# A change to a kernel

A Trainium2 kernel in Tile for eight cores. Each change is traced through the code before it is run; then its result is given, and at the end why.

## The inputs

From the reference program:

~~~python
kernel_name = 'mk_adaln_ffn_d1_seqx_r2_4e4282'
~~~

The reference program's inputs, by name, type and shape, before any split over the cores:

~~~text
x: bfloat16 [8, 512, 512]
cond_256: bfloat16 [8, 128]
L0_cond_q_right: bfloat16 [4, 128]
L0_cond_spectral_gate: bfloat16 [1, 1, 1, 128]
L0_ffn_gate_w: bfloat16 [8, 512]
L0_ffn_w1: bfloat16 [8, 512, 512]
L0_ffn_w2: bfloat16 [8, 512, 512]
~~~

## The kernel

This version passes the check below.

~~~python
import numpy as np
import ml_dtypes
from concourse import mybir, bass
import concourse.tile as tile
from concourse.libnrt import PhysicalAddress, logical_to_physical_core_id, get_dma_mask_from_physical
AF = mybir.ActivationFunctionType
ALU = mybir.AluOpType
AX = mybir.AxisListType
BF = mybir.dt.bfloat16
F32 = mybir.dt.float32
def input_shard_spec():
    ax = ("core_a", "core_b", "hbm")
    return {"x": (ax, None, None), "L0_ffn_w1": (ax, None, None), "L0_ffn_w2": (ax, None, None)}
def _consts():
    p = np.arange(128)
    perm = np.zeros((128, 45), np.float32)
    Lt = [[(0, 1), (1, -1), (2, -1), (3, -1)], [(1, 1), (0, 1), (3, -1), (2, 1)],
          [(2, 1), (3, 1), (0, 1), (1, -1)], [(3, 1), (2, -1), (1, 1), (0, 1)]]
    Rt = [[(0, 1), (1, 1), (2, 1), (3, 1)], [(1, -1), (0, 1), (3, -1), (2, 1)],
          [(2, -1), (3, 1), (0, 1), (1, -1)], [(3, -1), (2, -1), (1, 1), (0, 1)]]
    for i in range(4):
        for k in range(4):
            q, s = Lt[i][k]
            perm[q, i * 4 + k] = s
    for k in range(4):
        for j in range(4):
            q, s = Rt[k][j]
            perm[8 + q, 16 + j * 4 + k] = s
    perm[12, 32] = 1
    for r in range(8):
        perm[r, 33 + r] = 1
    for r in range(4):
        perm[8 + r, 41 + r] = 1
    ident = np.eye(128)
    U = (p[:, None] < p[None, :]).astype(np.float32)
    ones = np.ones((128, 128))
    iota = np.broadcast_to((np.arange(64) - 128.0).reshape(1, 4, 1, 16), (128, 4, 8, 16)).reshape(128, 512)
    gmask = (p[:, None] // 16 == np.arange(8)[None, :]).astype(np.float32)
    e8 = np.arange(8)
    th = np.where(e8[None, :] < e8[:, None], 0.0, np.where(e8[None, :] > e8[:, None], 1.2e-38, 3e38))
    th = np.broadcast_to(th.astype(np.float32).reshape(1, 64), (128, 64))
    ca = np.concatenate([ident, perm], 1).astype(ml_dtypes.bfloat16)
    cb = np.concatenate([U, ones, U - 1, iota, gmask], 1).astype(ml_dtypes.bfloat16)
    sel = (p[:, None] % 16 == p[None, :] % 16).astype(np.float32)
    o = np.arange(2)
    kk = (p[:, None] // 16) * 2 + o[None, :] + 1
    steps = np.concatenate([kk * (16.0 ** -i) for i in range(1, 7)], 1)
    rk8 = np.broadcast_to(-(np.arange(8) + 1.0).reshape(1, 8), (128, 8))
    iqf = -128.0 + 16 * np.arange(4)[None, :] + p[:, None] % 16
    cf = np.concatenate([th, sel, gmask, steps, rk8, iqf, -193 - iqf], 1).astype(np.float32)
    return ca, cb, cf
def kernel(tc, ins, outs):
    nc = tc.nc
    out = outs[0]
    can, cbn, cfn = _consts()
    cad = nc.inline_tensor(np.ascontiguousarray(can), name="cad")
    cbd = nc.inline_tensor(np.ascontiguousarray(cbn), name="cbd")
    cfd = nc.inline_tensor(np.ascontiguousarray(cfn), name="cfd")
    x, w1, w2 = ins["x"], ins["L0_ffn_w1"], ins["L0_ffn_w2"]
    V, A, P, T = nc.vector, nc.scalar, nc.gpsimd, nc.tensor
    with tc.sbuf_pool(name="sb", bufs=1) as sb, tc.sbuf_pool(name="rot", bufs=2) as rot2, \
            tc.psum_pool(name="tp", bufs=2) as ptp, tc.psum_pool(name="mm", bufs=4) as pmm, \
            tc.psum_pool(name="sm", bufs=2) as psm:
        xs = sb.tile([128, 4, 512], BF, name="xs")
        w1s = sb.tile([128, 4, 512], BF, name="w1s")
        w2s = sb.tile([128, 4, 512], BF, name="w2s")
        S = sb.tile([13, 128], BF, name="S")
        gw = sb.tile([8, 512], BF, name="gw")
        ca = sb.tile(list(can.shape), BF, name="ca")
        cb = sb.tile(list(cbn.shape), BF, name="cb")
        cf = sb.tile(list(cfn.shape), F32, name="cf")
        eps = sb.tile([128, 1], F32, name="eps")
        mhalf = sb.tile([128, 2], F32, name="mhalf")
        P.memset(mhalf[:], -0.5)
        dum = sb.tile([128, 1], F32, name="dum")
        V.memset(eps[:], 1e-8)
        xv = x[0].rearrange("(t p) d -> p t d", p=128)
        A.dma_start(out=ca[:], in_=cad[:, :])
        A.dma_start(out=S[12:13, :], in_=ins["L0_cond_spectral_gate"][0, 0, :, :])
        A.activation(dum[:], eps[:], AF.Exp)
        P.dma_start(out=gw[:], in_=ins["L0_ffn_gate_w"][:, :])
        nc.sync.dma_start(out=xs[:, 0:2, :], in_=xv[:, 0:2, :])
        nc.sync.dma_start(out=S[0:8, :], in_=ins["cond_256"][:, :])
        nc.sync.dma_start(out=S[8:12, :], in_=ins["L0_cond_q_right"][:, :])
        nc.sync.dma_start(out=xs[:, 2:4, :], in_=xv[:, 2:4, :])
        nc.sync.dma_start(out=w1s[:], in_=w1[0].rearrange("(t p) d -> p t d", p=128))
        nc.sync.dma_start(out=cf[:], in_=cfd[:, :])
        nc.sync.dma_start(out=cb[:], in_=cbd[:, :])
        nc.sync.dma_start(out=w2s[:], in_=w2[0].rearrange("(t p) d -> p t d", p=128))
        ident, perm = ca[:, 0:128], ca[:, 128:173]
        U, ones, Um1 = (cb[:, k * 128:(k + 1) * 128] for k in range(3))
        iota, gmask = cb[:, 384:896], cb[:, 896:904]
        th, sel, gmf, steps, rk8 = cf[:, 0:64], cf[:, 64:192], cf[:, 192:200], cf[:, 200:212], cf[:, 212:220]
        iq = [cf[:, 220:224], cf[:, 224:228]]
        wu = sb.tile([128, 512], BF, name="wu")
        V.memset(wu[:], 0.0)
        wT1 = sb.tile([128, 4, 512], BF, name="wT1")
        wT2 = sb.tile([128, 4, 512], BF, name="wT2")
        w1r = sb.tile([128, 4, 512], BF, name="w1r")
        D = sb.tile([128, 4, 4, 128], BF, name="D")
        NG = (4, 3)
        iotar = sb.tile([128, 512], BF, name="iotar")
        xga = [sb.tile([128, 8, 4, NG[k], 16], BF, name=f"xga{k}") for k in range(2)]
        xgr = [sb.tile([128, 8, 4, NG[k], 16], BF, name=f"xgr{k}") for k in range(2)]
        Ra = sb.tile([128, 8, 4], F32, name="Ra")
        kpm = sb.tile([128, 8, 4], BF, name="kpm")
        Ka = sb.tile([128, 8, 4], BF, name="Ka")
        Yb = [sb.tile([128, NG[q // 2], 256], BF, name=f"Yb{q}") for q in range(4)]
        rec = [sb.tile([128, 8, 256], BF, name=f"rec{k}") for k in range(8)]
        ob = [sb.tile([128, 256], BF, name=f"ob{k}") for k in range(8)]
        def warm(n):
            w_ = pmm.tile([128, 512], F32, name="wps", tag="mm")
            for _ in range(n):
                T.matmul(w_[:], lhsT=wu[:, 0:128], rhs=wu[:], start=True, stop=True)
        def wtrans(src, dst, m, eng):
            ps = ptp.tile([128, 4, 2, 128], BF, name="ps", tag="tp")
            for u in range(2):
                for j in range(4):
                    T.transpose(ps[:, j, u, :], src[:, m + u, j * 128:(j + 1) * 128], ident)
            return lambda j2: eng(out=dst[:, j2 * 2:j2 * 2 + 2, m * 128:(m + 2) * 128], in_=ps[:, j2 * 2:j2 * 2 + 2, :, :].rearrange("p j u c -> p j (u c)"))
        ET = mybir.EngineType
        with tc.collective(replica_groups=[list(range(8))], shared_outs=[t[:] for t in xgr + [Ra, Ka] + Yb + rec], sems=16) as cc:
          with tc.manual_schedule(engines={ET.PE, ET.DVE, ET.Activation, ET.Pool}):
            warm(6)
            xT = sb.tile([128, 4, 512], BF, name="xT")
            def xtrans(t):
                ps = ptp.tile([128, 4, 128], BF, name="ps", tag="tp")
                for j in range(4):
                    T.transpose(ps[:, j, :], xs[:, t, j * 128:(j + 1) * 128], ident)
                A.copy(out=xT[:, :, t * 128:(t + 1) * 128], in_=ps[:])
            xtrans(0)
            pp = psm.tile([128, 45], F32, name="pp", tag="sm")
            T.matmul(pp[:], lhsT=S[:], rhs=perm[0:13, :], start=True, stop=True)
            gp = psm.tile([128, 4, 8], BF, name="gp", tag="sm")
            for i in range(4):
                T.transpose(gp[:, i, :], gw[:, i * 128:(i + 1) * 128], ident[0:8, 0:8])
            xtrans(1)
            xtrans(2)
            xtrans(3)
            warm(1)
            pr = sb.tile([128, 45], F32, name="pr")
            V.tensor_copy(out=pr[:], in_=pp[:])
            sq = sb.tile([128, 12], F32, name="sq")
            nn = sb.tile([128, 2], F32, name="nn")
            V.scalar_tensor_tensor(sq[:, 0:8], pr[:, 33:41], 1.0, pr[:, 33:41], op0=ALU.mult, op1=ALU.mult, accum_out=nn[:, 0:1])
            V.scalar_tensor_tensor(sq[:, 8:12], pr[:, 41:45], 1.0, pr[:, 41:45], op0=ALU.mult, op1=ALU.mult, accum_out=nn[:, 1:2])
            mp = sb.tile([128, 4, 4, 4], F32, name="mp")
            V.tensor_tensor(mp[:], pr[:, 0:16].rearrange("p (i k) -> p i k", i=4).unsqueeze(2).to_broadcast([128, 4, 4, 4]),
                            pr[:, 16:32].rearrange("p (j k) -> p j k", j=4).unsqueeze(1).to_broadcast([128, 4, 4, 4]), op=ALU.mult)
            gt = sb.tile([128, 4, 8], F32, name="gt")
            V.tensor_copy(out=gt[:], in_=gp[:])
            sn = sb.tile([128, 2], F32, name="sn")
            P.tensor_scalar(sn[:], nn[:], 1e-8, None, op0=ALU.add)
            rn = sb.tile([128, 2], F32, name="rn")
            P.tensor_tensor(rn[:], sn[:], mhalf[:], op=ALU.pow)
            M = sb.tile([128, 4, 4], F32, name="M")
            V.tensor_reduce(out=M[:], in_=mp[:], axis=AX.X, op=ALU.add)
            G = sb.tile([128, 4, 8], F32, name="G")
            gm = sb.tile([128, 4, 8, 4], F32, name="gm")
            V.tensor_tensor(gm[:], M[:].rearrange("p i j -> p j i").unsqueeze(2).to_broadcast([128, 4, 8, 4]),
                            gt[:].rearrange("p i e -> p e i").unsqueeze(1).to_broadcast([128, 4, 8, 4]), op=ALU.mult)
            V.tensor_reduce(out=G[:], in_=gm[:], axis=AX.X, op=ALU.add)
            sc = sb.tile([128, 1], F32, name="sc")
            V.scalar_tensor_tensor(sc[:], rn[:, 0:1], rn[:, 1:2], pr[:, 32:33], op0=ALU.mult, op1=ALU.mult)
            G3 = sb.tile([128, 4, 3, 8], BF, name="G3")
            V.tensor_scalar(G3[:, :, 0, :], G[:], sc[:], None, op0=ALU.mult)
            Ms = sb.tile([128, 4, 4], F32, name="Ms")
            V.tensor_scalar(Ms[:], M[:], sc[:], None, op0=ALU.mult)
            G1 = sb.tile([128, 4, 8], F32, name="G1")
            V.scalar_tensor_tensor(G1[:], G[:], sc[:], G3[:, :, 0, :], op0=ALU.mult, op1=ALU.subtract)
            V.tensor_copy(out=G3[:, :, 1, :], in_=G1[:])
            V.tensor_tensor(G3[:, :, 2, :], G1[:], G3[:, :, 1, :], op=ALU.subtract)
            for i in range(4):
                V.tensor_scalar(D[:, 0, i, :], ident, Ms[:, i, 0:1], None, op0=ALU.mult)
            for j in range(1, 4):
                P.tensor_tensor(D[:, j, :, :], ident.unsqueeze(1).to_broadcast([128, 4, 128]), Ms[:, :, j].unsqueeze(2).to_broadcast([128, 4, 128]), op=ALU.mult)
            P.tensor_scalar(iotar[:], iota, -1.0, -193.0, op0=ALU.mult, op1=ALU.add)
            w1a_ev = wtrans(w1s, wT1, 0, A.copy)
            w1a_ev(0)
            w1a_ev(1)
            lph = []
            for h in range(2):
                lp = psm.tile([128, 2, 24], F32, name="lp", tag="sm")
                lph.append(lp)
                for u in range(2):
                    for j in range(4):
                        T.matmul(lp[:, u, :], lhsT=xT[:, j, (2 * h + u) * 128:(2 * h + u + 1) * 128], rhs=G3[:, j, :, :].rearrange("p a e -> p (a e)"), start=(j == 0), stop=(j == 3))
            B2, E8 = [128, 2, 8], [128, 2, 8, 8]
            hv = range(2)
            def tl(nm, shape, dt=F32):
                return [sb.tile(shape, dt, name=f"{nm}{h}") for h in hv]
            lg, mx, dl, d2, bf, cx, cs, s9 = (tl(n, sh) for n, sh in (
                ("lg", B2), ("mx", [128, 2]), ("dl", B2), ("d2", E8), ("bf", E8), ("cx", E8), ("cs", B2), ("s9", [128, 2])))
            F4 = [128, 4, 8]
            ex, rk, pb, Q, am, asg = (sb.tile(F4, F32 if n != "asg" else BF, name=n) for n in ("ex", "rk", "pb", "Q", "am", "asg"))
            ri = sb.tile([128, 4], F32, name="ri")
            sm = sb.tile([128, 4], F32, name="smx")
            Rm = sb.tile([128, 8, 4], F32, name="Rm")
            O = sb.tile([128, 4, 4, 8, 16], BF, name="O")
            thv = th.rearrange("p (a b) -> p a b", a=8).unsqueeze(1).to_broadcast(E8)
            po, pmx = [None] * 2, tl("pmx", [128, 2, 8, 16], BF)
            def hs(h):
                return slice(2 * h, 2 * h + 2)
            def f_lg(h):
                V.tensor_reduce(out=lg[h][:], in_=lph[h][:].rearrange("p t (a e) -> p t e a", a=3), axis=AX.X, op=ALU.add)
            def f_mx(h):
                V.tensor_reduce(out=mx[h][:], in_=lg[h][:], axis=AX.X, op=ALU.max)
            def f_dl(h):
                V.tensor_tensor(dl[h][:], lg[h][:], mx[h][:].unsqueeze(2).to_broadcast(B2), op=ALU.subtract)
                A.activation(ex[:, hs(h), :], dl[h][:], AF.Exp)
            def f_d2(h):
                V.tensor_tensor(d2[h][:], lg[h][:].unsqueeze(2).to_broadcast(E8), lg[h][:].unsqueeze(3).to_broadcast(E8), op=ALU.subtract)
            def f_bf(h):
                V.tensor_tensor(bf[h][:], d2[h][:], thv, op=ALU.is_ge)
            def f_sm(h):
                V.tensor_reduce(out=sm[:, hs(h)], in_=ex[:, hs(h), :], axis=AX.X, op=ALU.add)
            def f_s9(h):
                V.tensor_scalar(s9[h][:], sm[:, hs(h)], 0.9, None, op0=ALU.mult)
            def f_cx(h):
                V.tensor_tensor(cx[h][:], bf[h][:], ex[:, hs(h), :].unsqueeze(2).to_broadcast(E8), op=ALU.mult)
            def f_cs(h):
                V.tensor_reduce(out=cs[h][:], in_=cx[h][:], axis=AX.X, op=ALU.add)
            def f_asg(h):
                V.tensor_tensor(asg[:, hs(h), :], cs[h][:], s9[h][:].unsqueeze(2).to_broadcast(B2), op=ALU.is_lt)
            def f_po(h):
                p_ = psm.tile([128, 2, 8], F32, name="po", tag="sm")
                po[h] = p_
                T.matmul(p_[:, 0, :], lhsT=U, rhs=asg[:, 2 * h, :], start=True, stop=True)
                T.matmul(p_[:, 1, :], lhsT=U, rhs=asg[:, 2 * h + 1, :], start=True, stop=False)
                T.matmul(p_[:, 1, :], lhsT=ones, rhs=asg[:, 2 * h, :], start=False, stop=True)
            def f_rk(h):
                V.tensor_reduce(out=rk[:, hs(h), :], in_=bf[h][:], axis=AX.X, op=ALU.add)
            def f_pmx(h):
                V.scalar_tensor_tensor(pmx[h][:].rearrange("p t e q -> p (t e) q"), asg[:, hs(h), :].rearrange("p t e -> p (t e)").unsqueeze(2).to_broadcast([128, 16, 16]), -128.0,
                                       po[h][:].rearrange("p t e -> p (t e)").unsqueeze(2).to_broadcast([128, 16, 16]), op0=ALU.mult, op1=ALU.add)
            def f_O(t, a, b):
                tab = (iotar[:] if t > 1 else iota).rearrange("p (g f) -> p g f", g=4)
                V.tensor_tensor(O[:, t, a:b, :, :].rearrange("p g e q -> p g (e q)"), tab[:, a:b, :],
                                pmx[t // 2][:, t % 2, :, :].rearrange("p e q -> p (e q)").unsqueeze(1).to_broadcast([128, b - a, 128]), op=ALU.is_equal)
            w1b_ev = wtrans(w1s, wT1, 2, A.copy)
            w1b_ev(0)
            for f, h in ((f_lg, 0), (f_lg, 1), (f_mx, 0), (f_d2, 0), (f_dl, 0), (f_mx, 1), (f_bf, 0), (f_dl, 1), (f_d2, 1), (f_cx, 0), (f_sm, 0)):
                f(h)
            w1b_ev(1)
            clock = [0]
            def run(*gens, events=()):
                events = events if isinstance(events, list) else list(events)
                for g_ in gens:
                    for dur, fn in g_:
                        while events and events[0][0] <= clock[0]:
                            events.pop(0)[1]()
                        fn()
                        clock[0] += dur
            psr = {}
            def rot_half(j, f):
                if j not in psr:
                    pr_ = pmm.tile([128, 512], F32, name="mmr", tag="mm")
                    psr[j] = pr_
                def mmf(i):
                    T.matmul(psr[j][:, f * 256:(f + 1) * 256], lhsT=D[:, j, i, :], rhs=wT1[:, i, f * 256:(f + 1) * 256], start=(i == 0), stop=(i == 3))
                for i in range(4):
                    yield 131, lambda i=i: mmf(i)
                if f == 1:
                    A.copy(out=w1r[:, j, :], in_=psr[j][:])
            def ev_po0():
                for f, h in ((f_bf, 1), (f_cs, 0), (f_s9, 0), (f_cx, 1), (f_asg, 0), (f_sm, 1), (f_cs, 1), (f_s9, 1)):
                    f(h)
                f_po(0)
            def ev_po1():
                f_rk(0)
                f_asg(1)
                V.reciprocal(ri[:], sm[:])
                f_rk(1)
                f_po(1)
                P.tensor_tensor(pb[:], ex[:], ri[:].unsqueeze(2).to_broadcast(F4), op=ALU.mult)
                P.tensor_scalar(am[:], asg[:], 1e9, -1e9, op0=ALU.mult, op1=ALU.add)
                f_pmx(0)
                V.scalar_tensor_tensor(Q[:], rk[:], 1.0, pb[:], op0=ALU.add, op1=ALU.subtract)
                V.tensor_tensor(Rm[:].rearrange("p e t -> p t e"), am[:], Q[:], op=ALU.subtract)
                cc.remote_dma_broadcast_einops(Ra[:], Rm[:], remote_sem=cc.sems[2], rearrange="R p S t -> S p R t")
                cc.wait_inc(cc.sems[2], 16, acquire=[Ra[:]])
                f_O(1, 0, 4)
                f_O(0, 0, 3)
                f_pmx(1)
                f_O(3, 0, 1)
            events = [(9500, ev_po0), (10400, ev_po1)]
            clock[0] = 7800
            run(*(rot_half(j, f) for j, f in ((0, 0), (1, 0), (2, 0), (0, 1), (1, 1), (3, 0), (2, 1), (3, 1))), events=events)
            def gmm(ps, lo, hi, t, a, b, j, first, last):
                T.matmul(ps[:, lo:hi, :, :], lhsT=xs[:, t, j * 128:(j + 1) * 128], rhs=O[:, t, a:b, :, :], start=first, stop=last)
            gps = {}
            def gather0a():
                for j in range(4):
                    gps[j] = pmm.tile([128, 4, 8, 16], F32, name="mmg", tag="mm")
                    yield 250, lambda j=j: gmm(gps[j], 0, 4, 1, 0, 4, j, True, False)
                    yield 190, lambda j=j: gmm(gps[j], 0, 3, 0, 0, 3, j, False, False)
            def gather0b(engs):
                for j in range(4):
                    yield 70, lambda j=j: gmm(gps[j], 3, 4, 3, 0, 1, j, False, True)
                    engs[j](out=xga[0][:, :, j, :, :].rearrange("c e g q -> c g e q"), in_=gps[j][:])
            def gather1(engs):
                for j in range(4):
                    ps = pmm.tile([128, 3, 8, 16], F32, name="mmg", tag="mm")
                    yield 190, lambda: gmm(ps, 0, 3, 2, 1, 4, j, True, False)
                    yield 190, lambda: gmm(ps, 0, 3, 3, 1, 4, j, False, True)
                    engs[j](out=xga[1][:, :, j, :, :].rearrange("c e g q -> c g e q"), in_=ps[:])
                gsend(1)
            def gsend(k):
                cc.remote_dma_broadcast_einops(xgr[k][:].rearrange("c s j g q -> c s (j g q)"), xga[k][:].rearrange("c s j g q -> c s (j g q)"), remote_sem=cc.sems[k], rearrange="R p S f -> S p R f")
                cc.wait_inc(cc.sems[k], 16, acquire=[xgr[k][:]])
            def w2t(m):
                def go():
                    ev = wtrans(w2s, wT2, m, A.copy)
                    ev(0)
                    ev(1)
                yield 500, go
            hT = [sb.tile([128, 4, NG[k], 8, 16], BF, name=f"hT{k}") for k in range(2)]
            def w1_half(k):
                for m in range(4):
                    ph = pmm.tile([128, 8, NG[k], 16], F32, name="mmh", tag="mm")
                    def mmf(j):
                        T.matmul(ph[:], lhsT=w1r[:, j, m * 128:(m + 1) * 128], rhs=xgr[k][:, :, j, :, :].rearrange("c s g q -> c s (g q)"), start=(j == 0), stop=(j == 3))
                    for j in range(4):
                        yield 66 * NG[k], lambda j=j: mmf(j)
                    A.activation(hT[k][:, m, :, :, :].rearrange("f g s q -> f s g q"), ph[:], AF.Gelu)
            def w2_piece(k, dq, engs):
                q = 2 * k + dq
                Ys = rot2.tile([128, NG[k], 256], BF, name=f"Ys{k}")
                for g2 in range(2):
                    ng_ = min(2, NG[k] - 2 * g2)
                    py = pmm.tile([128, 2, 256], F32, name="mmy", tag="mm")
                    def mmf(g1, f):
                        T.matmul(py[:, g1, :], lhsT=hT[k][:, f, g2 * 2 + g1, :, :].rearrange("f s q -> f (s q)"), rhs=wT2[:, f, dq * 256:(dq + 1) * 256], start=(f == 0), stop=(f == 3))
                    for g1 in range(ng_):
                        for f in range(4):
                            yield 131, lambda g1=g1, f=f: mmf(g1, f)
                    engs[g2](out=Ys[:, g2 * 2:g2 * 2 + ng_, :], in_=py[:, 0:ng_, :])
                cc.remote_dma_broadcast_einops(Yb[q][:], Ys[:], remote_sem=cc.sems[4 + q], rearrange="R (S p) g f -> S (R p) g f")
                cc.wait_inc(cc.sems[4 + q], 16, acquire=[Yb[q][:]])
            PT = sb.tile([128, 4, 4, 128], BF, name="PT")
            posS = sb.tile([128, 4, 128], BF, name="posS")
            srep = sb.tile([128, 4, 128], BF, name="srep")
            scr = sb.tile([128, 4, 8, 16], BF, name="scr")
            GR = ((0, 3), (0, 4), (1, 4), (0, 4))
            def posrep():
                ps = ptp.tile([128, 4, 128], BF, name="pst", tag="tp")
                def mmf():
                    for t in range(4):
                        T.transpose(ps[:, t, :], pmx[t // 2][:, t % 2, :, :].rearrange("p e q -> p (e q)"), ident)
                yield 300, mmf
                A.copy(out=posS[:], in_=ps[:])
            def f_pt0(h, g):
                t0 = 2 * h
                if (h, g) in ((0, 3), (1, 0)):
                    t0 += 1
                V.tensor_scalar(PT[:, t0:2 * h + 2, g, :], posS[:, t0:2 * h + 2, :], iq[h][:, g:g + 1], None, op0=ALU.is_equal)
            fills = [(h, g) for h in range(2) for g in range(4)]
            def sreps(h):
                hs_ = slice(2 * h, 2 * h + 2)
                V.tensor_tensor(scr[:, hs_, :, :], pb[:, hs_, :].unsqueeze(3).to_broadcast([128, 2, 8, 16]),
                                Ka[:].rearrange("p e t -> p t e")[:, hs_, :].unsqueeze(3).to_broadcast([128, 2, 8, 16]), op=ALU.mult)
                ps = ptp.tile([128, 2, 128], BF, name="psr", tag="tp")
                def mmf():
                    for u in range(2):
                        T.transpose(ps[:, u, :], scr[:, 2 * h + u, :, :].rearrange("p e q -> p (e q)"), ident)
                yield 140, mmf
                A.copy(out=srep[:, 2 * h:2 * h + 2, :], in_=ps[:])
                for t in (2 * h, 2 * h + 1):
                    a, b = GR[t]
                    V.tensor_tensor(PT[:, t, a:b, :], PT[:, t, a:b, :], srep[:, t, :].unsqueeze(1).to_broadcast([128, b - a, 128]), op=ALU.mult)
            def scatter(k, dq, u):
                q = 2 * k + dq
                t = 2 * k + u
                po2 = pmm.tile([128, 256], F32, name="mmo", tag="mm")
                if k == 0:
                    L = [(g, Yb[dq][:, g, :]) for g in range(3 + u)]
                else:
                    L = [(0, Yb[dq][:, 3, :])] * u + [(g, Yb[q][:, g - 1, :]) for g in range(1, 4)]
                def mmf():
                    for i, (g, yv) in enumerate(L):
                        T.matmul(po2[:], lhsT=PT[:, t, g, :], rhs=yv, start=(i == 0), stop=(i == len(L) - 1))
                yield 131 * len(L), mmf
                V.tensor_tensor(ob[2 * q + u][:], po2[:], xs[:, t, dq * 256:(dq + 1) * 256], op=ALU.add)
            def p2p(ks):
                for arm in tc.SwitchCoreId([mybir.EngineType.Pool], n=128):
                    me = arm.logical
                    r = me % 8
                    sphys = int(arm) % 128
                    dphys = logical_to_physical_core_id(me - r, arm.node_id_4) % 128
                    pa = PhysicalAddress.from_phys(dphys, node_id=arm.node_id_4)
                    if r != 0:
                        mask = get_dma_mask_from_physical(sphys, dphys)
                        for k in ks:
                            cc.remote_dma(rec[k][:, r, :], ob[k][:], remote_sem=cc.sems[8 + k], pid=pa.pnc, routing_id=pa.rid, dma_engine_mask=mask)
                    else:
                        n = sum(bin(get_dma_mask_from_physical(logical_to_physical_core_id(me + q, arm.node_id_4) % 128, sphys)).count('1') for q in range(1, 8))
                        for k in ks:
                            cc.wait_inc(cc.sems[8 + k], n, acquire=[rec[k][:]])
            sst = {}
            def ev_a0():
                Rf = Ra[:].rearrange("p s t -> p (s t)")
                gA = sb.tile([128, 8, 32], BF, name="gA")
                V.tensor_tensor(gA[:], Rf.unsqueeze(1).to_broadcast([128, 8, 32]), rk8.unsqueeze(2).to_broadcast([128, 8, 32]), op=ALU.is_ge)
                cA = sb.tile([128, 8], BF, name="cA")
                with nc.allow_low_precision(reason='integers up to 32'):
                    V.tensor_reduce(out=cA[:], in_=gA[:], axis=AX.X, op=ALU.add)
                sst["cA"] = cA
            def ev_a():
                Rf = Ra[:].rearrange("p s t -> p (s t)")
                tA = psm.tile([128, 8], F32, name="tA", tag="sm")
                T.matmul(tA[:], lhsT=ones, rhs=sst["cA"][:], start=True, stop=True)
                nA = sb.tile([128, 1], F32, name="nA")
                jA = sb.tile([128, 8], F32, name="jA")
                V.tensor_scalar(jA[:], tA[:], 511.5, 0.0, op0=ALU.is_lt, op1=ALU.add, accum_out=nA[:])
                rA = sb.tile([128, 1], F32, name="rA")
                V.tensor_scalar(rA[:], nA[:], 1.0, None, op0=ALU.add)
                Rk = sb.tile([128, 8, 32], F32, name="Rk")
                V.scalar_tensor_tensor(Rk[:], Rf.unsqueeze(1).to_broadcast([128, 8, 32]), rA[:], gmf.unsqueeze(2).to_broadcast([128, 8, 32]), op0=ALU.add, op1=ALU.mult)
                Ru = sb.tile([128, 32], F32, name="Ru")
                V.tensor_scalar(Ru[:], Rf, rA[:], None, op0=ALU.add)
                sst.update(Rk=Rk, Ru=Ru)
                sst["rp"] = ptp.tile([128, 256], F32, name="rp", tag="tp")
            def ev_rp():
                rp = sst["rp"]
                T.matmul(rp[:], lhsT=sel, rhs=sst["Rk"][:].rearrange("p a s -> p (a s)"), start=True, stop=True)
                base = sb.tile([128, 7], F32, name="base")
                V.memset(base[:, 0:1], 0.0)
                sst.update(Rr=rp, base=base, thr=steps[:, 0:2])
                counts(0)
            def counts(it):
                cnt = rot2.tile([128, 2], BF, name="cnt")
                junk = rot2.tile([128, 2, 256], BF, name="junk")
                for o in range(2):
                    V.tensor_scalar(junk[:, o, :], sst["Rr"][:], sst["thr"][:, o:o + 1], 0.0, op0=ALU.is_ge, op1=ALU.add, accum_out=cnt[:, o:o + 1])
                sst["cnt"] = cnt
                if it < 5:
                    pre = steps[:, 2:4]
                    if it:
                        pre = rot2.tile([128, 2], F32, name="pre")[:]
                        V.tensor_scalar(pre, steps[:, 2 * it + 2:2 * it + 4], sst["base"][:, it:it + 1], None, op0=ALU.add)
                    sst["pre"] = pre
                for _ in range(2):
                    if fills and it:
                        f_pt0(*fills.pop(0))
            def ev_level(it):
                base = sst["base"]
                tot = psm.tile([128, 2, 8], F32, name="tot", tag="sm")
                for o in range(2):
                    T.matmul(tot[:, o, :], lhsT=sst["cnt"][:, o:o + 1].to_broadcast([128, 128]), rhs=gmask, start=True, stop=True)
                nk = rot2.tile([128, 1], F32, name="nk")
                jk = rot2.tile([128, 16], F32, name="jk")
                V.tensor_scalar(jk[:], tot[:].rearrange("p o g -> p (o g)"), 511.5, 0.0, op0=ALU.is_ge, op1=ALU.add, accum_out=nk[:])
                if it < 5:
                    thr = rot2.tile([128, 2], F32, name="thr")
                    V.scalar_tensor_tensor(thr[:], nk[:].to_broadcast([128, 2]), 16.0 ** -(it + 1), sst["pre"], op0=ALU.mult, op1=ALU.add)
                    sst["thr"] = thr
                V.scalar_tensor_tensor(base[:, it + 1:it + 2], nk[:], 16.0 ** -(it + 1), base[:, it:it + 1], op0=ALU.mult, op1=ALU.add)
                if it < 5:
                    counts(it + 1)
                    return
                v = base[:, 6:7]
                gtk = sb.tile([128, 32], BF, name="gtk")
                ng = sb.tile([128, 1], BF, name="ng")
                V.tensor_scalar(gtk[:], sst["Ru"][:], v, 0.0, op0=ALU.is_gt, op1=ALU.add, accum_out=ng[:])
                eq = sb.tile([128, 32], BF, name="eq")
                V.tensor_scalar(eq[:], sst["Ru"][:], v, None, op0=ALU.is_equal)
                eqc = sb.tile([128, 32], BF, name="eqc")
                V.tensor_tensor_scan(eqc[:], ones[:, 0:32], eq[:], 0.0, op0=ALU.mult, op1=ALU.add)
                sst.update(gtk=gtk, ng=ng, eq=eq, eqc=eqc)
            def ev_keep():
                kp = psm.tile([128, 32], F32, name="kp", tag="sm")
                T.matmul(kp[:], lhsT=ones, rhs=sst["ng"][:].to_broadcast([128, 32]), start=True, stop=False)
                T.matmul(kp[:], lhsT=Um1, rhs=sst["eq"][:], start=False, stop=False)
                T.matmul(kp[:], lhsT=ones, rhs=sst["eqc"][:], start=False, stop=True)
                ek = sb.tile([128, 32], BF, name="ek")
                V.scalar_tensor_tensor(ek[:], kp[:], 511.5, sst["eq"][:], op0=ALU.is_lt, op1=ALU.mult)
                V.tensor_tensor(kpm[:].rearrange("p s t -> p (s t)"), sst["gtk"][:], ek[:], op=ALU.add)
                cc.remote_dma_broadcast_einops(Ka[:], kpm[:], remote_sem=cc.sems[3], rearrange="R p S t -> S p R t")
                cc.wait_inc(cc.sems[3], 16, acquire=[Ka[:]])
            def ev_run(*gens):
                run(*gens)
            T0 = 14100
            events = [(T0, ev_a), (T0 + 1300, ev_rp)]
            T1 = T0 + 2300
            events += [(T1 + 1560 * it, lambda it=it: ev_level(it)) for it in range(6)]
            T2 = T1 + 1560 * 5 + 1250
            events += [(T2, ev_keep)]
            clock[0] = 12200
            ev_a0()
            run(gather0a())
            f_O(2, 1, 4)
            run(gather0b((V.tensor_copy, A.copy, V.tensor_copy, A.copy)))
            gsend(0)
            f_O(3, 1, 4)
            run(w2t(0), gather1((A.copy,) * 4), posrep(), events=events)
            A.activation(dum[:], xga[1][:, 0, 3, 0, 0:1], AF.Gelu)
            run(w2t(2), w1_half(0), w2_piece(0, 0, (A.copy, A.copy)), w2_piece(0, 1, (A.copy, A.copy)), events=events)
            T3 = T2 + 2400
            events += [(T3, lambda: ev_run(sreps(0)))]
            run(w1_half(1), events=events)
            while events:
                events.pop(0)[1]()
            run(scatter(0, 0, 0), scatter(0, 0, 1))
            p2p((0, 1))
            run(scatter(0, 1, 0), scatter(0, 1, 1))
            p2p((2, 3))
            run(w2_piece(1, 0, (A.copy, V.tensor_copy)), sreps(1), w2_piece(1, 1, (A.copy, V.tensor_copy)))
            run(scatter(1, 0, 0), scatter(1, 0, 1))
            p2p((4, 5))
            run(scatter(1, 1, 0), scatter(1, 1, 1))
            p2p((6, 7))
        for arm in tc.SwitchCoreId([mybir.EngineType.SP], n=128):
            if arm.logical % 8 == 0:
                for k in range(8):
                    t, dq = 2 * (k // 4) + k % 2, (k // 2) % 2
                    nc.sync.dma_start(out=out[0, t * 128:(t + 1) * 128, dq * 256:(dq + 1) * 256], in_=ob[k][:])
                    nc.sync.dma_start(out=out[1:8, t * 128:(t + 1) * 128, dq * 256:(dq + 1) * 256].rearrange("r p d -> p r d"), in_=rec[k][:, 1:8, :])
~~~

## The check

Each version is built for the chip and then run in the instruction-level simulator with its race detector on. The run must end, and the outputs must be finite and agree with the reference within bounds. A version can fail by a data race, a semaphore race, a deadlock, NaN or inf, wrong values, a read of memory that it has not written, or a refusal by the build. The simulator fills memory that was never written with NaN and refuses most reads of bytes that still belong to an earlier tile. Tile gives a tile its slot at its first write; tiles of one tag take their slots in the order in which the code first writes them, while other ready work may be reordered; a deadlock over slots is found when the kernel is built.

## Change 1, to the kernel above

~~~diff
--- before.py
+++ after.py
@@ -289,25 +289,23 @@
             def gmm(ps, lo, hi, t, a, b, j, first, last):
                 T.matmul(ps[:, lo:hi, :, :], lhsT=xs[:, t, j * 128:(j + 1) * 128], rhs=O[:, t, a:b, :, :], start=first, stop=last)
             gps = {}
-            def gather0a():
+            def gsend(k, a):
+                cc.remote_dma_broadcast_einops(xgr[k][:, :, a:a + 2, :, :].rearrange("c s j g q -> c s (j g q)"), xga[k][:, :, a:a + 2, :, :].rearrange("c s j g q -> c s (j g q)"), remote_sem=cc.sems[k], rearrange="R p S f -> S p R f")
+                if a:
+                    cc.wait_inc(cc.sems[k], 32, acquire=[xgr[k][:]])
+            def gather(k, engs):
                 for j in range(4):
-                    gps[j] = pmm.tile([128, 4, 8, 16], F32, name="mmg", tag="mm")
-                    yield 250, lambda j=j: gmm(gps[j], 0, 4, 1, 0, 4, j, True, False)
-                    yield 190, lambda j=j: gmm(gps[j], 0, 3, 0, 0, 3, j, False, False)
-            def gather0b(engs):
-                for j in range(4):
-                    yield 70, lambda j=j: gmm(gps[j], 3, 4, 3, 0, 1, j, False, True)
-                    engs[j](out=xga[0][:, :, j, :, :].rearrange("c e g q -> c g e q"), in_=gps[j][:])
-            def gather1(engs):
-                for j in range(4):
-                    ps = pmm.tile([128, 3, 8, 16], F32, name="mmg", tag="mm")
-                    yield 190, lambda: gmm(ps, 0, 3, 2, 1, 4, j, True, False)
-                    yield 190, lambda: gmm(ps, 0, 3, 3, 1, 4, j, False, True)
-                    engs[j](out=xga[1][:, :, j, :, :].rearrange("c e g q -> c g e q"), in_=ps[:])
-                gsend(1)
-            def gsend(k):
-                cc.remote_dma_broadcast_einops(xgr[k][:].rearrange("c s j g q -> c s (j g q)"), xga[k][:].rearrange("c s j g q -> c s (j g q)"), remote_sem=cc.sems[k], rearrange="R p S f -> S p R f")
-                cc.wait_inc(cc.sems[k], 16, acquire=[xgr[k][:]])
+                    ps = pmm.tile([128, NG[k], 8, 16], F32, name="mmg", tag="mm")
+                    if k == 0:
+                        yield 250, lambda: gmm(ps, 0, 4, 1, 0, 4, j, True, False)
+                        yield 190, lambda: gmm(ps, 0, 3, 0, 0, 3, j, False, False)
+                        yield 70, lambda: gmm(ps, 3, 4, 3, 0, 1, j, False, True)
+                    else:
+                        yield 190, lambda: gmm(ps, 0, 3, 2, 1, 4, j, True, False)
+                        yield 190, lambda: gmm(ps, 0, 3, 3, 1, 4, j, False, True)
+                    engs[j](out=xga[k][:, :, j, :, :].rearrange("c e g q -> c g e q"), in_=ps[:])
+                    if j % 2:
+                        gsend(k, j - 1)
             def w2t(m):
                 def go():
                     ev = wtrans(w2s, wT2, m, A.copy)
@@ -405,6 +403,8 @@
                 with nc.allow_low_precision(reason='integers up to 32'):
                     V.tensor_reduce(out=cA[:], in_=gA[:], axis=AX.X, op=ALU.add)
                 sst["cA"] = cA
+                f_O(2, 1, 4)
+                f_O(3, 1, 4)
             def ev_a():
                 Rf = Ra[:].rearrange("p s t -> p (s t)")
                 tA = psm.tile([128, 8], F32, name="tA", tag="sm")
@@ -479,22 +479,17 @@
                 cc.wait_inc(cc.sems[3], 16, acquire=[Ka[:]])
             def ev_run(*gens):
                 run(*gens)
-            T0 = 14100
-            events = [(T0, ev_a), (T0 + 1300, ev_rp)]
-            T1 = T0 + 2300
-            events += [(T1 + 1560 * it, lambda it=it: ev_level(it)) for it in range(6)]
-            T2 = T1 + 1560 * 5 + 1250
+            T0 = 13300
+            events = [(T0, ev_a), (T0 + 1150, ev_rp)]
+            T1 = T0 + 2150
+            events += [(T1 + 1600 * it, lambda it=it: ev_level(it)) for it in range(6)]
+            T2 = T1 + 1600 * 5 + 1250
             events += [(T2, ev_keep)]
             clock[0] = 12200
             ev_a0()
-            run(gather0a())
-            f_O(2, 1, 4)
-            run(gather0b((V.tensor_copy, A.copy, V.tensor_copy, A.copy)))
-            gsend(0)
-            f_O(3, 1, 4)
-            run(w2t(0), gather1((A.copy,) * 4), posrep(), events=events)
+            run(gather(0, (A.copy,) * 4), gather(1, (A.copy,) * 4), posrep(), events=events)
             A.activation(dum[:], xga[1][:, 0, 3, 0, 0:1], AF.Gelu)
-            run(w2t(2), w1_half(0), w2_piece(0, 0, (A.copy, A.copy)), w2_piece(0, 1, (A.copy, A.copy)), events=events)
+            run(w2t(0), w2t(2), w1_half(0), w2_piece(0, 0, (A.copy, A.copy)), w2_piece(0, 1, (A.copy, A.copy)), events=events)
             T3 = T2 + 2400
             events += [(T3, lambda: ev_run(sreps(0)))]
             run(w1_half(1), events=events)
~~~

### Trace

1. Hunks, in order.
   - Hunk 1 replaces `gather0a`, `gather0b`, `gather1` and the one-shot `gsend(k)` by `gather(k, engs)` and `gsend(k, a)`. It touches PSUM tag "mm", `xga`, `xgr` and `cc.sems[0]`, `cc.sems[1]`.
   - Hunk 2 moves `f_O(2, 1, 4)` and `f_O(3, 1, 4)` to the end of `ev_a0`. It touches `O`, `pmx`, `iotar`.
   - Hunk 3 sets T0 = 13300, the `ev_rp` offset to 1150, T1 = T0 + 2150 and the level step to 1600. It merges the gather runs into one `run(..., posrep(), events=events)` and moves `w2t(0)` behind it.

2. Semaphore of the split send. `gsend(k, 0)` is called at j = 1 and `gsend(k, 2)` at j = 3. Both broadcasts raise `cc.sems[k]`; the single wait is `cc.wait_inc(cc.sems[k], 32, acquire=[xgr[k][:]])`, under `if a:`. Could a wait be met by half of the data? The original wait was 16 for one broadcast, so two give 32, and there is no wait at 16. The Trainium skill's DMA page says an intermediate value does not tell which bytes have landed, and only the full count is taken here. The total of 32 needs both broadcasts complete, so this suspicion falls away.

3. Shapes of the halves. `xga[k]` is [128, 8, 4, NG, 16]. The slice `a:a + 2` gives [128, 8, 2, NG, 16], and (j g q) merges into one run of 2·NG·16 elements: 128 for k = 0, 96 for k = 1. The stride over s stays 4·NG·16. Slices 0:2 and 2:4 cover j = 0..3 without overlap. At j = 1 the evacuations of j = 0 and j = 1 already precede the send, and at j = 3 those of 2 and 3 do.

4. PSUM accumulation in `gather(0)`. One tile is [128, 4, 8, 16] fp32, 2048 bytes, one bank. The first matmul (t = 1, groups 0..4, start True) covers all 512 columns. The second adds t = 0 to groups 0..3, the third adds t = 3 to group 3, both with start False. The skill's PSUM page says a matmul without `first_mm` adds where the bit is set, and the first matmul set every column. The k = 1 tile holds 384 columns: start True covers all, then one add. The lambdas capture `ps` and `j` late, but `run` calls `fn()` before the generator resumes, so each sees its own j.

5. Rows of `O` read by the gathers. `gather(0)` reads O[1, 0:4], O[0, 0:3], O[3, 0:1], all written in `ev_po1`. `gather(1)` reads O[2, 1:4] and O[3, 1:4], now written in `ev_a0`, which is called before the run. `pmx[1]` comes from `f_pmx(1)` in `ev_po1`. All of these writers come earlier in the code. `ev_a0` first uses `Ra`, whose broadcast is sent in `ev_po1` without depending on a gather, so no circular wait appears.

6. Slots. "mm" has 4 slots; every gather tile is evacuated within its own trip, before the next is allocated. In "tp", `rp` occupies one of two slots from `ev_rp` until the last `counts`; `pst` and the two `w2t` tiles pass one after another through the other slot, each emptied by its A.copy calls. No slot cycle shows. `wT2` is first read in `w2_piece`, after both `w2t` calls in the same run, so moving `w2t(0)` leaves its write ahead of the read.

7. Events by hand. Event times are now: `ev_a` 13300, `ev_rp` 14450, T1 = 15450 for `ev_level(0)`, 17050 for `ev_level(1)`, and so on. `run` fires events with time ≤ clock before each `fn`, then adds the duration. The clock starts at 12200.
   - gather(0): each trip costs 250 + 190 + 70 = 510. The trips start at 12200, 12710, 13220, 13730 and end at 14240. `ev_a` fires at clock 13470, the second step of j = 2.
   - gather(1): eight steps of 190, at 14240, 14430, 14620, 14810, 15000, 15190, 15380, 15570, ending at 15760. `ev_rp` fires at 14620.
   - `ev_level(0)` needs clock ≥ 15450. At 15380 it does not fire; at 15570, the last matmul of j = 3, it does.
   - `posrep` issues its transposes at 15760 and `A.copy(out=posS[:], in_=ps[:])` after that.

8. Does `ev_level(0)` touch something that `posrep` writes? It ends in `counts(it + 1)`, that is `counts(1)`. There `for _ in range(2): if fills and it: f_pt0(*fills.pop(0))` holds, since it = 1 and `fills` has 8 entries. So `f_pt0(0, 0)` and `f_pt0(0, 1)` are emitted. Each runs `V.tensor_scalar(PT[:, t0:2 * h + 2, g, :], posS[:, t0:2 * h + 2, :], ...)`, reading `posS[:, 0:2, :]`.

9. Who writes `posS` before that? The only writer printed is the A.copy in `posrep`, reached after clock 15760. No memset of `posS` exists. `counts(0)`, called by `ev_rp`, skips the fills because it = 0, so the first read is exactly the one in step 8, emitted in code before the write. A dependency drawn from the code's order makes the later A.copy a write after the read, not its source.

10. Was the order different before? The old clock: gather0a 1760 to 13960, gather0b 280 to 14240, w2t(0) 500 to 14740, gather1 1520 to 16260, then `posrep` at 16260. The old `ev_level(0)` time was 14100 + 2300 = 16400, past the `posrep` step. The removal of `w2t(0)` from this run takes 500 off the `posrep` time, but T1 fell by 950, so the order flips. This is a certain consequence of the constants, independent of hardware timing.

11. Remaining reads. `f_pt0` writes `PT` from unwritten `posS` for t = 0..1, g = 0, and for t = 0..1, g = 1. Later fills, from `ev_level(1)` on, come after `posrep`. `sreps`, `scatter` and `p2p` are unchanged. The dummy `activation` reads `xga[1][:, 0, 3, 0, 0:1]`, written at j = 3 of gather(1).

12. Weighing. The split semaphore and the moved `f_O` calls hold. The fault met first, on every schedule, is two VectorE reads of `posS` before any instruction has written it. If the bytes were read as NaN, `is_equal` would only give zeros and wrong values downstream, but a read of never-written memory is met before that. The forecast is a failure by a read of unwritten memory.

Verdict before the run: it reads memory that it has not written, or goes out of bounds (chance of passing: 4 in 100).

### Result

The version read memory that it had not written, or went out of bounds.

~~~text
concourse.bass_interp.WorkerFailure: Worker process crashed during simulation: 1 (exit code 1), 2 (exit code 1), 3 (exit code 1), 4 (exit code 1), 5 (exit code 1), 6 (exit code 1), 7 (exit code 1), 8 (exit code 1)
Worker 1 raised RuntimeError: Attempt to read data for sbuf tensor posS_407 (id: 96) accessed memory that's uninitialized
(The other workers' errors are in this exception's `raised`, and on stderr.)
~~~

## Trying a fix

Steps 8 to 10 found it: Worker 1's uninitialized `posS_407` is the `posS` that `f_pt0` reads inside `ev_level(0)`, ahead of `posrep`. A repair must emit `posrep` before clock 15450; its only input, `pmx`, is ready after `ev_po1`, so it can precede `gather(1)` with the new event times kept.

~~~diff
--- before.py
+++ after.py
@@ -488,5 +488,5 @@
             clock[0] = 12200
             ev_a0()
-            run(gather(0, (A.copy,) * 4), gather(1, (A.copy,) * 4), posrep(), events=events)
+            run(gather(0, (A.copy,) * 4), posrep(), gather(1, (A.copy,) * 4), events=events)
             A.activation(dum[:], xga[1][:, 0, 3, 0, 0:1], AF.Gelu)
             run(w2t(0), w2t(2), w1_half(0), w2_piece(0, 0, (A.copy, A.copy)), w2_piece(0, 1, (A.copy, A.copy)), events=events)
~~~

`posrep` now runs at clock 14240 and its `A.copy` is emitted before `gather(1)` starts at 14540. `ev_level(0)` fires at 15490, so every `f_pt0` follows the write. `pst` takes its "tp" slot before `rp` and is emptied by the copy, which adds no slot cycle. All eight fills still precede `sreps(0)`. The remaining risk is a fault in the split sends or the later `w2t(0)` that the crash hid; both counts add to 32, so it seems small. Chance of passing: 85 in 100.

The patched version passed the check.

The run confirms that this order passes the check; it was not run on a chip. The patch cures the fault and keeps the whole change. It gives up only the place of `posrep`: its transposes and copy now precede `gather(1)` on their engines. "Its only input, `pmx`" is false: the transposes also take `ident`. "Must emit `posrep` before clock 15450" is too strict: delaying the fills or raising T1 would also do.

## Why change 1 failed

The deciding rule, from the code and the message, is that a read must follow its write in the order of emission. Tile takes dependencies from that order, so a later copy can only wait for the earlier reads. Before the change only the constants protected these lines: 16260 for `posrep` against 16400 for `ev_level(0)`. A chip would be harmed (not run): `PT` would be built from stale SBUF bytes and feed `scatter`.

The trace in hindsight. Steps 7 to 10 decided it, and their clock values hold on a recount. The patched version keeps the split sends with the count of 32, the moved `f_O` calls and the later `w2t(0)`, which settles the doubts of steps 2 to 6 for the simulator. The count also follows from how a rearranging broadcast signals: each of the eight senders adds 2 to every receiver's semaphore, 16 in all, so two broadcasts add 32. No step rested on left-out lines, and no second fault was named or appeared.

To carry over. When a change shifts event times or step durations in a hand-clocked emission order like `run`, recompute which event fires before which generator step, and check that each buffer an event reads has its writer emitted earlier.
